# Deeper gather and scatter pipeline in the edge phase of a GNN residual-norm kernel: ring depths, scatter lag, buffer layout and the semaphore counts that go with them

A Trainium2 kernel in raw Bass, reviewed for correctness before it was run.

## The reference

~~~python
import numpy as np
import jax
import jax.numpy as jnp
def _softmax(x, axis=-1):
    return jax.nn.softmax(x, axis=axis)
def _gelu(x):
    return jax.nn.gelu(x, approximate=True)
def _silu(x):
    return jax.nn.silu(x)
def _sigmoid(x):
    return jax.nn.sigmoid(x)
def _layernorm(x, axis=-1, eps=1e-05):
    m = jnp.mean(x, axis=axis, keepdims=True)
    v = jnp.var(x, axis=axis, keepdims=True)
    return (x - m) / jnp.sqrt(v + eps)
def _scatter_add(tgt, idx, src, axis=0):
    return tgt.at[idx].add(src)
def _segment_sum(src, seg, n):
    return jax.ops.segment_sum(src, seg, n)
kernel_name = 'mk_gnn_resnorm_d1_gnn_r64_caf647'
def setup_inputs(seed: int=0):
    np.random.seed(seed)
    _w = jnp.asarray
    def _rec_inputs():
        import jax
        import jax.numpy as jnp
        _gk = jax.random.key(seed)
        x = -0.0007083 + 1.001 * jax.random.normal(jax.random.fold_in(_gk, 1), (100000, 48), jnp.float32)
        src = jax.random.randint(jax.random.fold_in(_gk, 2), (25000,), 0, 100000, jnp.int32)
        dst = jax.random.randint(jax.random.fold_in(_gk, 3), (25000,), 0, 100000, jnp.int32)
        _o = jnp.argsort(dst, stable=True)
        src = src[_o]
        dst = dst[_o]
        edge_attr_40 = jax.random.uniform(jax.random.fold_in(_gk, 12), (25000, 40), jnp.float32, 0.0, 1)
        edge_weight = jax.random.uniform(jax.random.fold_in(_gk, 14), (25000,), jnp.float32, 0.0, 6.99999)
        node_type_119 = jax.random.randint(jax.random.fold_in(_gk, 15), (100000,), 0, 119, jnp.int32)
        node_vec = jax.random.uniform(jax.random.fold_in(_gk, 16), (100000,), jnp.float32, 0.0, 1.49999)
        return (x, src, dst, edge_attr_40, edge_weight, node_type_119, node_vec)
    x, src, dst, edge_attr_40, edge_weight, node_type_119, node_vec = _rec_inputs()
    def _L0_gnn_setup():
        import jax, jax.numpy as jnp
        import numpy as np
        CUTOFF = 6.0
        LN_EPS = 1e-05
        key = jax.random.key(seed)
        ks = jax.random.split(key, 16)
        N, E, H, R, NEL, G = (50000, 12500, 48, 40, 119, 32)
        inp = {'h': jax.random.normal(ks[0], (N, H), jnp.float32), 'edge_index': jax.random.randint(ks[1], (2, E), 0, N, jnp.int64), 'edge_attr': jax.random.uniform(ks[2], (E, R), jnp.float32), 'distances': jax.random.uniform(ks[3], (E,), jnp.float32) * 7.0, 'atom_z': jax.random.randint(ks[4], (N,), 0, NEL, jnp.int64), 'node_mult': jax.random.uniform(ks[5], (N,), jnp.float32) + 0.5, 'batch': jnp.zeros((N,), jnp.int64), 'W1': jax.random.normal(ks[6], (H, R), jnp.float32) / np.sqrt(R), 'b1': jax.random.normal(ks[7], (H,), jnp.float32) * 0.01, 'W2': jax.random.normal(ks[8], (H, H), jnp.float32) / np.sqrt(H), 'b2': jax.random.normal(ks[9], (H,), jnp.float32) * 0.01, 'emb': jax.random.normal(ks[10], (NEL, G), jnp.float32) * 0.01, 'adaptW': jax.random.normal(ks[11], (G, G), jnp.float32) * 0.01, 'gamma': jnp.ones((H,), jnp.float32), 'beta': jnp.zeros((H,), jnp.float32)}
        return inp
    _L0_gnn_all = _L0_gnn_setup()
    _L0_gnn_in = {k: v for k, v in _L0_gnn_all.items() if k in ('W1', 'b1', 'W2', 'b2', 'emb', 'adaptW', 'gamma', 'beta')}
    del _L0_gnn_all
    return {'x': x, 'src': src, 'dst': dst, 'edge_attr_40': edge_attr_40, 'edge_weight': edge_weight, 'node_type_119': node_type_119, 'node_vec': node_vec, 'L0_gnn_W1': _L0_gnn_in['W1'], 'L0_gnn_b1': _L0_gnn_in['b1'], 'L0_gnn_W2': _L0_gnn_in['W2'], 'L0_gnn_b2': _L0_gnn_in['b2'], 'L0_gnn_emb': _L0_gnn_in['emb'], 'L0_gnn_adaptW': _L0_gnn_in['adaptW'], 'L0_gnn_gamma': _L0_gnn_in['gamma'], 'L0_gnn_beta': _L0_gnn_in['beta']}
def reference(x, src, dst, edge_attr_40, edge_weight, node_type_119, node_vec, L0_gnn_W1, L0_gnn_b1, L0_gnn_W2, L0_gnn_b2, L0_gnn_emb, L0_gnn_adaptW, L0_gnn_gamma, L0_gnn_beta):
    import jax
    import jax.numpy as jnp
    def _L0_gnn_ref(h, edge_index, edge_attr, distances, atom_z, node_mult, batch, W1, b1, W2, b2, emb, adaptW, gamma, beta):
        import jax, jax.numpy as jnp
        import numpy as np
        CUTOFF = 6.0
        LN_EPS = 1e-05
        src, dst = (edge_index[0], edge_index[1])
        N = h.shape[0]
        gate = jax.nn.silu(edge_attr @ W1.T + b1) @ W2.T + b2
        ei = emb[atom_z[src]]
        ej = emb[atom_z[dst]]
        adapt_logit = jnp.sum(ei * (ej @ adaptW.T), axis=-1, keepdims=True)
        gate = gate + adapt_logit
        cw = jnp.where(distances < CUTOFF, 0.5 * (jnp.cos(jnp.pi * distances / CUTOFF) + 1.0), 0.0)
        mj = node_mult[dst]
        msg = gate * h[dst] * (cw * mj)[:, None]
        agg = jax.ops.segment_sum(msg, src, num_segments=N)
        tot = jax.ops.segment_sum(mj, src, num_segments=N)
        agg = agg / jnp.clip(tot, 1e-08, None)[:, None]
        x = h + agg
        mu = jnp.mean(x, axis=-1, keepdims=True)
        var = jnp.mean(jnp.square(x - mu), axis=-1, keepdims=True)
        return (x - mu) / jnp.sqrt(var + LN_EPS) * gamma + beta
    edge_index = jnp.stack([src, dst])
    batch0 = jnp.zeros((100000,), jnp.int32)
    x = _layernorm(x + _L0_gnn_ref(x, edge_index, edge_attr_40, edge_weight, node_type_119, node_vec, batch0, L0_gnn_W1, L0_gnn_b1, L0_gnn_W2, L0_gnn_b2, L0_gnn_emb, L0_gnn_adaptW, L0_gnn_gamma, L0_gnn_beta), axis=-1)
    return x
_drawn_inputs = setup_inputs
def setup_inputs(seed=0):
    import zlib
    import numpy as np
    out = dict(_drawn_inputs(seed))
    spreads = {'L0_gnn_gamma': (1.0, 0.2), 'L0_gnn_beta': (0.0, 0.1)}
    factors = {'node_vec': 64.0,
     'L0_gnn_b1': 64.0,
     'L0_gnn_b2': 45.691,
     'L0_gnn_emb': 64.0,
     'L0_gnn_adaptW': 64.0}
    for name, (base, spread) in spreads.items():
        noise = np.random.default_rng([zlib.crc32(name.encode()), seed]).standard_normal(out[name].shape)
        drawn = base * np.exp(spread * noise) if base else spread * noise
        out[name] = jnp.asarray(drawn.astype(out[name].dtype))
    for name, factor in factors.items():
        out[name] = (out[name] * factor).astype(out[name].dtype)
    return out
~~~

## The kernel before

This version passed the check below.

Parts that the change does not touch are left out, as marked.

~~~python
from contextlib import ExitStack
import concourse.bass as bass
from concourse import mybir
ALU = mybir.AluOpType
ACT = mybir.ActivationFunctionType
BF16 = mybir.dt.bfloat16
F32 = mybir.dt.float32
I32 = mybir.dt.int32
AX_X = mybir.AxisListType.X
P = 128
N = 100000
H = 48
E = 25000
R_ATTR = 40
NZ = 119
G = 32
CUTOFF = 6.0
EPS = 1e-5
TOT_MIN = 1e-8
C = 4
EC = C * P
A = 2
B = C // A
NCH = -(-E // EC)
EPAD = NCH * EC
NT = NCH * C
RING = 4
PEEL = RING + 1
assert (NCH - PEEL) % RING == 0
W = H + 2
S = H + 1
TRASH = N
LOADS = 11
PAD_ROW = N + 2 * P
SUM_J = 784
SUM_ROWS = P * SUM_J
CLEAR_J = 28
CLEAR_REP = 1
assert SUM_ROWS > PAD_ROW and SUM_J % (CLEAR_J * CLEAR_REP) == 0
ZK = 4
ZR = ZK * P
ZW = -(-N // ZR)
NJ = N // P
REST = N - NJ * P
XJ = NJ + 1
CJ = 17
CA = 10
TRING = 4
NST = XJ // CJ
TPEEL = 6
assert (NST - TPEEL) % TRING == 0
ARENA = 14096
BK = 65
assert NST * CJ == XJ
XLOOP = (NCH - PEEL) * CJ
SET_PHASE = 10
SET_VTS = 39
SET_TOTAL = 45
TRAIL = 7
OA, OB, OC = 2, 9, 12
SPLIT = ((0, CA), (CA, CJ))
LAST = 6
def gnn_resnorm(nc, x, table, src_row, cols, src_col, weight, attr, z_rows, z_before, w1, b1, w2, emb_t, adapt_t,
                gamma, beta, out):
    sums = nc.dram_tensor("sums", (SUM_ROWS, S), F32, kind="Internal").ap()
    ctx = ExitStack()
    with ctx:
        def sb(name, shape, dt):
            return ctx.enter_context(nc.sbuf_tensor(name, shape, dt))
        def sem(name):
            return ctx.enter_context(nc.semaphore(name))
        def bank(name):
            return ctx.enter_context(nc.psum_tensor(name, [P, 512], F32))
        xc = sb("xc", [P, XJ, H], F32)
        arena = sb("arena", [P, ARENA], F32)
        at = [0]
        def carve(n, dt=F32, parts=P):
            size = n if dt != BF16 else -(-n // 2)
            at[0] += size
            assert at[0] <= ARENA
            a = arena[0:parts, at[0] - size:at[0]]
            return (a if dt == F32 else a.bitcast(dt))[:, 0:n]
        def carve3(j, k, dt=F32, parts=P):
            return carve(j * k, dt, parts).rearrange("p (j k) -> p j k", k=k)
        row = [carve(EC, I32) for _ in range(RING)]
        att = [carve(B * P, parts=A * R_ATTR) for _ in range(RING)]
        hid = carve(B * P, parts=A * H + 1)
        clear = carve(CLEAR_J * S)
        over = at[0]
        mask = [carve(2 * 3 * P) for _ in range(2)]
        end = at[0]
        at[0] = over
        wt, ph, tf = carve(NT), carve(NT), carve(NT)
        ti = carve(NT, I32)
        assert at[0] <= end
        at[0] = end
        over = at[0]
        above = [carve3(ZK, EC, BF16) for _ in range(2)]
        apart = carve(EC, BF16)
        onehot = carve(EC, BF16)
        gated = carve3(C, H)
        end = at[0]
        at[0] = over
        z_own, z_bef = carve3(ZK, ZW, I32), carve3(ZK, ZW, I32)
        assert at[0] <= end
        at[0] = end
        col = [carve(C, I32) for _ in range(RING)]
        tg = [carve3(C, W) for _ in range(RING)]
        idx = [carve(C, I32) for _ in range(RING)]
        zb = carve(C, BF16)
        msg = carve3(C, H)
        rhs = carve3(C, S)
        agg = [carve3(C, S) for _ in range(2)]
        wj_a, wb_a = carve(C), carve(C)
        cnt, moved, adapt, z2 = carve(C), carve(C), carve(C), carve(C)
        picked = carve3(C, NZ, BF16)
        found = carve3(C, ZW, BF16)
        msum = carve3(C, 1)
        xsum = carve3(2 * CJ, 1)
        srci = carve(NT, I32)
        srcf, trash, cw, zcol = carve(NT), carve(NT), carve(NT), carve(NT)
        zdiff = carve3(ZK, ZW, BF16)
        tri = carve(2 * P)
        ident = carve(P, BF16)
        lane = carve(1)
        flip = carve(ZK)
        edge = carve(ZK)
        types = carve(NZ)
        nodes = carve(ZW)
        w1s = carve(A * H, parts=A * R_ATTR)
        b1s = carve(1, parts=A * H)
        w2s = carve(A * H, parts=A * H + 1)
        embs, vts = carve(NZ, parts=G), carve(NZ, parts=G)
        adps = carve(G, parts=G)
        pair = [carve(NZ, BF16, parts=NZ) for _ in range(3)]
        prest = carve(NZ, parts=NZ)
        edge_end = at[0]
        at[0] = 0
        agg_t = [carve3(CJ, S) for _ in range(TRING)]
        y_t = [carve3(CJ, H) for _ in range(TRING)]
        z_t = [carve3(CJ, H) for _ in range(TRING)]
        sq1 = carve3(CJ, H)
        sq2 = carve3(CJ, H)
        gam = sb("gam", [P, 1, H], F32)
        bet = sb("bet", [P, 1, H], F32)
# ... lines 146 to 155 left out
        rs1 = [sb(f"rs1_{n}", [P, CJ, 1], F32) for n in range(2)]
        rs2 = [sb(f"rs2_{n}", [P, CJ, 1], F32) for n in range(TRING)]
        bet_part = sb("bet_part", [P, 1, H], BF16)
        vsum = [sb(f"vsum{n}", [P, CJ, 1], F32) for n in range(2)]
        ps = [ctx.enter_context(nc.psum_tensor(f"ps{n}", [P, 2, 512], F32)) for n in range(4)]
        p_type, p_hid = ps[0][:, 0, :], ps[0][:, 1, :]
        p_gate, p_pair = ps[1][:, 0, :], ps[1][:, 1, :]
        p_agg = ps[2][:, 0, :]
        p_look = [ps[3][:, n, :] for n in range(2)]
        p_z = ps
        s_w = sem("s_w")
        s_x = sem("s_x")
        s_xp = [sem(f"s_xp{r}") for r in range(RING)]
        s_clear = sem("s_clear")
        s_zero = sem("s_zero")
        s_col = [sem(f"s_col{r}") for r in range(RING)]
        s_row = [sem(f"s_row{r}") for r in range(RING)]
        s_tg = [sem(f"s_tg{r}") for r in range(RING)]
        s_sc = sem("s_sc")
        s_pool = sem("s_pool")
        s_pe = sem("s_pe")
        s_cst = sem("s_cst")
        s_xpad = sem("s_xpad")
        s_set = sem("s_set")
        s_vt = sem("s_vt")
        s_pair0 = sem("s_pair0")
        s_sin = sem("s_sin")
        s_ab = sem("s_ab")
        s_apart = sem("s_apart")
        s_look = sem("s_look")
# ... lines 186 to 190 left out
        s_ad = sem("s_ad")
        s_g1 = sem("s_g1")
        s_si = sem("s_si")
        s_g2 = sem("s_g2")
        s_wj = sem("s_wj")
        s_wb = sem("s_wb")
        s_gp = sem("s_gp")
        s_mask = sem("s_mask")
        s_moved = sem("s_moved")
        s_idx = sem("s_idx")
# ... lines 201 to 212 left out
        block = ctx.enter_context(nc.Block())
        def chunks(eng, body, start=PEEL, end=NCH):
            for c in range(start):
                body(c, c)
            assert start >= PEEL - 1 and (end - start) % RING == 0
            with eng.Fori(0, (end - start) // RING) as i:
                for k in range(RING):
                    body(i * RING + (start + k), start + k)
        def nth(c, first, ring, each):
            if isinstance(c, int):
                return (c // ring + 1) * each
            return (c - first % ring) * (each // ring) + each
        def row_z(q, a, b):
            n = int(a >= CA)
            return p_z[q][:, n, (a - n * CA) * H:(b - n * CA) * H].rearrange("p (j k) -> p j k", k=H)
        def turns(eng, body):
            for n in range(TPEEL):
                body(n, n, lambda lag, n=n: n >= lag)
            with eng.Fori(0, (NST - TPEEL) // TRING) as i:
                for k in range(TRING):
                    body(i * TRING + (TPEEL + k), TPEEL + k, lambda lag: True)
            for n in range(NST, NST + LAST):
                body(n, n, lambda lag, n=n: n - lag < NST)
        @block.sync
        def _(sp):
            x_v = x[0:NJ * P, :].rearrange("(p j) c -> p j c", p=P)
            for r in range(TRING):
                sp.sem_inc(s_out[r], 16)
            def load(m, f, ahead=True):
                if ahead:
                    r = f % RING
                    if f >= RING:
                        sp.wait_ge(s_tg[r], nth(m, f, RING, 64) - 64)
                    sp.dma_start(col[r][:, :], cols[bass.ds(m, 1)].rearrange("a p k -> (a p) k")).then_inc(s_col[r], 16)
                if f >= 1:
                    c, r = m - 1, (f - 1) % RING
                    if f > RING:
                        sp.wait_ge(s_mask, c - (RING - 1))
                        sp.wait_ge(s_ab, c - (RING - 1))
                        sp.wait_ge(s_g1, c - (RING - 1))
                    sp.dma_start(row[r][:, :], src_row[bass.ds(c, 1), :].partition_broadcast(P).rearrange("p a k -> p (a k)")).then_inc(s_row[r], 16)
                    sp.dma_start(att[r], attr[bass.ds(c, 1)].rearrange("a r k -> (a r) k")).then_inc(s_row[r], 16)
                if f == PEEL - 1:
                    sp.wait_ge(s_xpad, 1)
                    sp.dma_start(xc[:, XLOOP:NJ, :], x_v[:, XLOOP:NJ, :]).then_inc(s_x, 16)
                    sp.dma_start(xc[0:REST, NJ, :], x[NJ * P:N, :]).then_inc(s_x, 16)
                if ahead and f >= PEEL:
                    lo = (m - PEEL) * CJ
                    sp.dma_start(xc[:, bass.ds(lo, CJ), :], x_v[:, bass.ds(lo, CJ), :]).then_inc(s_xp[f % RING], 16)
            chunks(sp, load)
            load(NCH, NCH, ahead=False)
            sums_v = sums[0:NJ * P, :].rearrange("(p j) c -> p j c", p=P)
            out_v = out[0:NJ * P, :].rearrange("(p j) c -> p j c", p=P)
            sp.wait_ge(s_sc, NCH * 64)
            sp.wait_ge(s_gp, NCH)
            sp.wait_ge(s_ag, NCH)
            def fetch(k, f):
                q = f % TRING
                if f >= TRING:
                    sp.wait_ge(s_t, k - (TRING - 1))
                for a, b in ((0, CJ // 2), (CJ // 2, CJ)):
                    sp.dma_start(agg_t[q][:, a:b, :], sums_v[:, bass.ds(k * CJ + a, b - a), :]).then_inc(s_agg[q], 16)
            def store(k, f):
                sp.wait_ge(s_o, k + 1)
                sp.wait_ge(s_op, k + 1)
                sp.dma_start(out_v[:, bass.ds(k * CJ, CJ), :], z_t[f % TRING]).then_inc(s_out[f % TRING], 16)
            first = TRAIL + 2
            for k in range(first):
                fetch(k, k)
                if k >= TRAIL:
                    store(k - TRAIL, k - TRAIL)
            last = NST - 1
            assert (last - first) % TRING == 0
            with sp.Fori(0, (last - first) // TRING) as i:
                for k in range(TRING):
                    fetch(i * TRING + (first + k), first + k)
                    store(i * TRING + (first + k - TRAIL), first + k - TRAIL)
            q = last % TRING
            sp.wait_ge(s_t, last - (TRING - 1))
            sp.dma_start(agg_t[q][:, 0:CJ - 1, :], sums_v[:, last * CJ:NJ, :]).then_inc(s_agg[q], 16)
            sp.dma_start(agg_t[q][0:REST, CJ - 1, :], sums[NJ * P:N, :]).then_inc(s_agg[q], 16)
            for k in range(last - TRAIL, last):
                store(k, k)
            sp.wait_ge(s_o, NST)
            sp.wait_ge(s_op, NST)
            sp.dma_start(out_v[:, last * CJ:NJ, :], z_t[q][:, 0:CJ - 1, :]).then_inc(s_out[q], 16)
            sp.dma_start(out[NJ * P:N, :], z_t[q][0:REST, CJ - 1, :]).then_inc(s_out[q], 16)
            for r in range(TRING):
                sp.wait_ge(s_out[r], 16 * (1 + len(range(r, NST, TRING)) + (r == q)))
        @block.gpsimd
        def _(pool):
# ... lines 304 to 306 left out
            nc.gpsimd.iota(lane[:, :], [[0, 1]], base=0, channel_multiplier=-1,
                           allow_small_or_imprecise_dtypes=True).then_inc(s_cst, 1)
            nc.gpsimd.iota(types[:, :], [[2, NZ]], base=0, channel_multiplier=0,
                           allow_small_or_imprecise_dtypes=True).then_inc(s_cst, 1)
            nc.gpsimd.iota(trash[:, :].rearrange("p (g b) -> p g b", b=2), [[0, NT // 2], [P, 2]], base=TRASH,
                           channel_multiplier=1, allow_small_or_imprecise_dtypes=True).then_inc(s_cst, 1)
            nc.gpsimd.iota(nodes[:, :], [[1, ZW]], base=0, channel_multiplier=0,
                           allow_small_or_imprecise_dtypes=True).then_inc(s_cst, 1)
            nc.gpsimd.iota(edge[:, :], [[-P * ZW, ZK]], base=0, channel_multiplier=-ZW,
                           allow_small_or_imprecise_dtypes=True).then_inc(s_cst, 1)
            nc.gpsimd.memset(flip[:, :], -1.0).then_inc(s_cst, 1)
            nc.gpsimd.memset(identf[:, :], 0.0).then_inc(s_cst, 1)
# ... lines 319 to 330 left out
                                    base=0, pattern=[[-1, P]], channel_multiplier=1).then_inc(s_cst, 1)
            def gather(c, f, ts):
                r = f % RING
                if 0 in ts:
                    pool.wait_ge(s_col[r], nth(c, f, RING, 16))
                    if f >= RING:
                        pool.wait_ge(s_msg, c - (RING - 1))
                pool.sem_inc(s_pool, 1)
                for t in ts:
                    pool.indirect_dma_start(tg[r][:, t, :], None, table, bass.IndirectOffsetOnAxis(
                        ap=col[r][:, t:t + 1], axis=0)).then_inc(s_tg[r], 16)
            def scatter(c, f, g):
                r, q = f % RING, f % 2
                if g == 0:
                    pool.wait_ge(s_ev, c + 1)
                    pool.wait_ge(s_idx, c + 1)
                if not (f == 0 and g == 0):
                    pool.wait_ge(s_sc, c * 64 + 32 * g)
                else:
                    pool.wait_ge(s_zero, 16 * (SUM_J // (CLEAR_J * CLEAR_REP)))
                pool.sem_inc(s_pool, 1)
                for t in (2 * g, 2 * g + 1):
                    pool.indirect_dma_start(sums, bass.IndirectOffsetOnAxis(ap=idx[r][:, t:t + 1], axis=0),
                                            agg[q][:, t, :], None, compute_op=ALU.add).then_inc(s_sc, 16)
            LAG = 4
            def turn(c, f):
                gather(c, f, (0, 1))
                if f >= LAG:
                    scatter(c - LAG, f - LAG, 0)
                gather(c, f, (2, 3))
                if f >= LAG:
                    scatter(c - LAG, f - LAG, 1)
            chunks(pool, turn)
            for c in range(NCH - LAG, NCH):
                scatter(c, c, 0)
                scatter(c, c, 1)
            def turn_t(n, f, on):
# ... lines 368 to 382 left out
                    nc.gpsimd.tensor_tensor(y_t[q], y_t[q], gam[:, :, :].broadcast_to([P, CJ, H]), ALU.mult).then_inc(s_v, 1)
            turns(pool, turn_t)
        @block.scalar
        def _(act):
            big = CLEAR_J * CLEAR_REP
            zeros = clear.rearrange("p (a k) -> p a k", a=1).broadcast_to([P, CLEAR_REP, CLEAR_J * S])
            def zero(n):
                act.dma_start(sums.rearrange("(p j) c -> p (j c)", p=P)[:, n * big * S:(n + 1) * big * S].rearrange(
                    "p (a k) -> p a k", a=CLEAR_REP), zeros).then_inc(s_zero, 16)
            act.dma_start(srci[:, :], src_col).then_inc(s_w, 16)
            act.dma_start(wt[:, :], weight).then_inc(s_w, 16)
            act.wait_ge(s_clear, 1)
            for n in range(2):
                zero(n)
            act.dma_start(embs[:, :], emb_t).then_inc(s_w, 16)
            act.dma_start(adps[:, :], adapt_t).then_inc(s_w, 16)
            act.dma_start(z_own, z_rows).then_inc(s_w, 16)
            act.dma_start(z_bef, z_before).then_inc(s_w, 16)
            act.dma_start(w1s[:, :], w1).then_inc(s_w, 16)
            act.dma_start(b1s[:, :], b1).then_inc(s_w, 16)
            act.dma_start(w2s[:, :], w2).then_inc(s_w, 16)
            act.dma_start(gam[:, 0, :], gamma.partition_broadcast(P).rearrange("p a k -> p (a k)")).then_inc(s_w, 16)
            act.dma_start(bet[:, 0, :], beta.partition_broadcast(P).rearrange("p a k -> p (a k)")).then_inc(s_w, 16)
            for n in range(2, SUM_J // big):
                zero(n)
            act.wait_ge(s_set, SET_PHASE)
            nc.scalar.activation(tf[:, :], ph[:, :], ACT.Sin, scale=6.283185).then_inc(s_sin, 1)
            act.wait_ge(s_w, 16 * LOADS)
            act.wait_ge(s_set, SET_TOTAL)
            def compare(c, f, ks):
                if 0 in ks:
                    act.wait_ge(s_row[f % RING], nth(c, f, RING, 32))
                    if f >= 2:
                        act.wait_ge(s_look, 2 * (c - 1))
                for k in ks:
                    last = nc.scalar.activation(above[f % 2][:, k, :], row[f % RING], ACT.Sign, bias=edge[:, k:k + 1])
                if ZK - 1 in ks:
                    last.then_inc(s_ab, 1)
            def one_hot(c, f):
                act.wait_ge(s_bc, c + 1)
                nc.scalar.activation(apart, p_type[:, 0:EC], ACT.Abs, bias=lane).then_inc(s_apart, 1)
                act.wait_ge(s_apart, c + 1)
                if f >= 1:
                    act.wait_ge(s_aa, c)
                nc.scalar.activation(onehot, apart, ACT.Relu, scale=-1.0, bias=1.0).then_inc(s_oh, 1)
            def layer(c, f):
                act.wait_ge(s_g1, c + 1)
                if f >= 1:
                    act.wait_ge(s_g2, c)
                nc.scalar.activation(hid[0:A * H, :], p_hid[0:A * H, 0:B * P], ACT.Silu, bias=b1s).then_inc(s_si, 1)
            def gates(c, f):
                act.wait_ge(s_g2, c + 1)
                act.wait_ge(s_wb, c + 1)
                if f >= 1:
                    act.wait_ge(s_m1, c)
                for t in range(C):
                    last = nc.scalar.activation(gated[:, t, :], p_gate[:, t * H:(t + 1) * H], ACT.Identity,
                                                scale=wj_a[:, t:t + 1], bias=wb_a[:, t:t + 1])
                last.then_inc(s_gp, 1)
            def evacuate(c, f):
                act.wait_ge(s_ag, c + 1)
                if f >= 2:
                    act.wait_ge(s_sc, (c - 1) * 64)
                nc.scalar.activation(agg[f % 2], p_agg[:, 0:C * S].rearrange("p (t k) -> p t k", k=S),
                                     ACT.Copy).then_inc(s_ev, 1)
            def turn(c, f, more=True):
                if more:
                    compare(c + 1, f + 1, (0, 1))
                    one_hot(c + 1, f + 1)
                    layer(c + 1, f + 1)
                    compare(c + 1, f + 1, (2,))
                gates(c, f)
                if f >= 1:
                    evacuate(c - 1, f - 1)
                if more:
                    compare(c + 1, f + 1, (3,))
            compare(0, 0, range(ZK))
            one_hot(0, 0)
            layer(0, 0)
            chunks(act, turn, PEEL - 1, NCH - 1)
            turn(NCH - 1, NCH - 1, more=False)
            evacuate(NCH - 1, NCH - 1)
            def scaled(k, f, a, b):
                q = f % TRING
# ... lines 467 to 469 left out
            def turn_t(n, f, on):
# ... lines 471 to 481 left out
                if on(2):
                    k = n - 2
                    act.wait_ge(s_s1, k + 1)
                    if f >= 3:
                        act.wait_ge(s_r1, k)
                    nc.scalar.activation(sd[0][:, :, :], ss[0][:, :, :], ACT.Sqrt, scale=1.0 / H, bias=eps[:, :]).then_inc(s_d1, 1)
                if on(6):
                    scaled(n - 6, f - 6, OA, OB)
                if on(5):
                    k = n - 5
                    act.wait_ge(s_s2, k + 1)
                    if f >= 6:
                        act.wait_ge(s_r2, k)
                    nc.scalar.activation(sd[1][:, :, :], ss[1][:, :, :], ACT.Sqrt, scale=1.0 / H, bias=eps[:, :]).then_inc(s_d2, 1)
                if on(6):
                    act.wait_ge(s_op, n - 5)
# ... lines 498 to 506 left out
        def _(dve):
# ... lines 508 to 512 left out
            V = nc.vector
            V.memset(xc[:, NJ, :], 0.0).then_inc(s_xpad, 1)
            link(V.memset(eps[:, :], EPS))
            link(V.memset(hid, 1.0))
# ... lines 517 to 524 left out
            link(V.tensor_tensor(ph[:, :], ph[:, :], tf[:, :], ALU.add))
            assert done[0] == SET_PHASE
            link(V.tensor_copy(srcf[:, :], srci[:, :]))
            dve.wait_ge(s_cst, 16)
# ... lines 529 to 536 left out
            link(V.tensor_tensor(zcol[:, :], zcol[:, :], ph[:, :], ALU.subtract))
            link(V.tensor_scalar(edge[:, :], edge[:, :], 0.5, None, ALU.add))
            for k in range(ZK):
                link(V.scalar_tensor_tensor(zdiff[:, k, :], z_bef[:, k, :], flip[:, k:k + 1], z_own[:, k, :], ALU.mult, ALU.add))
# ... lines 541 to 551 left out
            dve.wait_ge(s_vt, 1)
            link(V.tensor_copy(vts[:, :], p_hid[0:G, 0:NZ]))
            s_vts = done[0]
            dve.wait_ge(s_pair0, 1)
            link(V.tensor_copy(prest[:, :], p_pair[0:NZ, 0:NZ]))
            for n in range(3):
                link(V.tensor_copy(pair[n][:, :], prest[:, :]))
                if n < 2:
                    link(V.tensor_tensor(prest[:, :], prest[:, :], pair[n][:, :], ALU.subtract))
            assert done[0] == SET_TOTAL and s_vts == SET_VTS
            def partner(c, f):
                dve.wait_ge(s_tg[f % RING], nth(c, f, RING, 64))
                if f >= 1:
                    dve.wait_ge(s_bc, c)
                V.tensor_copy(zb, tg[f % RING][:, :, H + 1].bitcast(I32)).then_inc(s_zb, 1)
            def select(c, f, g):
                dve.wait_ge(s_look, c * 2 + (g + 1))
                for b in range(2):
                    t = 2 * g + b
                    last = V.scalar_tensor_tensor(found[:, t, :], nodes[:, :], zcol[:, bass.ds(c * C + t, 1)],
                                                  p_look[g][:, b * ZW:(b + 1) * ZW], ALU.is_equal, ALU.mult,
                                                  accum_out=z2[:, t:t + 1])
                last.then_inc(s_found, 1)
            def compare(c, f, g):
                q, r = f % 2, f % RING
                if g == 0:
                    dve.wait_ge(s_row[r], nth(c, f, RING, 32))
                    if f >= 2:
                        dve.wait_ge(s_ag, c - 1)
                    if f >= 1:
                        dve.wait_ge(s_moved, c)
                for b in range(2):
                    t = 2 * g + b
                    last = V.scalar_tensor_tensor(
                        mask[q][:, g * 3 * P + b * P:g * 3 * P + b * P + (b + 1) * P],
                        row[r][:, 2 * g * P:(2 * g + b + 1) * P], srcf[:, bass.ds(c * C + t, 1)],
                        tri[:, (1 - b) * P:2 * P], ALU.is_equal, ALU.mult, accum_out=cnt[:, t:t + 1])
                if g == 1:
                    last.then_inc(s_mask, 1)
            def chunk(c, f, more=True):
                r = f % RING
# ... lines 593 to 601 left out
                                                  p_pair[:, t * NZ:(t + 1) * NZ], ALU.is_equal, ALU.mult,
                                                  accum_out=adapt[:, t:t + 1])
                last.then_inc(s_ad, 1)
                if f >= 1:
                    dve.wait_ge(s_gp, c)
                V.tensor_tensor(wj_a[:, :], cw[:, bass.ds(c * C, C)], tg[r][:, :, H], ALU.mult).then_inc(s_wj, 1)
                dve.wait_ge(s_wj, c + 1)
                dve.wait_ge(s_ad, c + 1)
                V.tensor_tensor(wb_a[:, :], wj_a[:, :], adapt[:, :], ALU.mult).then_inc(s_wb, 1)
                piece = f >= PEEL - 1 and more
                if piece:
                    lo = (c - (PEEL - 1)) * CJ
                    dve.wait_ge(s_xp[(f + 1) % RING], (c - f) * (16 // RING) + 16)
                    V.reduce_sum(xsum[:, 0:CJ, :], xc[:, bass.ds(lo, CJ), :], axis=AX_X).then_inc(s_xs, 1)
                compare(c, f, 1)
                dve.wait_ge(s_mask, c + 1)
                V.scalar_tensor_tensor(moved[:, :], cnt[:, :], 1.5, trash[:, bass.ds(c * C, C)],
                                       ALU.is_gt, ALU.mult).then_inc(s_moved, 1)
                dve.wait_ge(s_gp, c + 1)
                V.tensor_tensor(msg[:, :, :], gated[:, :, :], tg[r][:, :, 0:H], ALU.mult).then_inc(s_m1, 1)
                dve.wait_ge(s_moved, c + 1)
                if f >= RING:
                    dve.wait_ge(s_sc, (c - (RING - 1)) * 64)
                V.tensor_tensor(idx[r][:, :], moved[:, :], srcf[:, bass.ds(c * C, C)], ALU.add).then_inc(s_idx, 1)
                if f >= 1:
                    dve.wait_ge(s_ag, c)
# ... lines 628 to 630 left out
                if piece:
                    dve.wait_ge(s_xs, c - (PEEL - 2))
                    V.scalar_tensor_tensor(xc[:, bass.ds(lo, CJ), :], xsum[:, 0:CJ, :].broadcast_to([P, CJ, H]), -1.0 / H,
                                           xc[:, bass.ds(lo, CJ), :], ALU.mult, ALU.add).then_inc(s_xd, 1)
                dve.wait_ge(s_m2, c + 1)
                V.scalar_tensor_tensor(rhs[:, :, 0:H], msum[:, :, :].broadcast_to([P, C, H]), -1.0 / H,
                                       msg[:, :, :], ALU.mult, ALU.add).then_inc(s_msg, 1)
            partner(0, 0)
            chunks(dve, chunk, PEEL - 1, NCH - 1)
            chunk(NCH - 1, NCH - 1, more=False)
            dve.wait_ge(s_x, 32)
            lo = XLOOP
            V.reduce_sum(xsum[:, :, :], xc[:, lo:XJ, :], axis=AX_X).then_inc(s_xs, 1)
            dve.wait_ge(s_xs, NCH - PEEL + 1)
            V.scalar_tensor_tensor(xc[:, lo:XJ, :], xsum[:, :, :].broadcast_to([P, XJ - lo, H]), -1.0 / H,
                                   xc[:, lo:XJ, :], ALU.mult, ALU.add).then_inc(s_xd, 1)
            def turn_t(n, f, on):
                if on(2):
# ... lines 649 to 671 left out
                if on(1):
                    k, q = n - 1, (f - 1) % TRING
                    dve.wait_ge(s_t, k + 1)
                    V.tensor_tensor(y_t[q], y_t[q], xc[:, bass.ds(k * CJ, CJ), :], ALU.add).then_inc(s_y, 1)
                if on(0):
                    r = f % TRING
                    dve.wait_ge(s_agg[r], nth(n, f, TRING, 32))
                    if f >= 1:
                        dve.wait_ge(s_rt, n)
                    V.tensor_scalar(rm[:, :, :], agg_t[r][:, :, H:S], TOT_MIN, None, ALU.max).then_inc(s_rm, 1)
                if on(5):
                    k, q = n - 5, (f - 5) % TRING
                    dve.wait_ge(s_d2, k + 1)
                    dve.wait_ge(s_out[q], nth(k, f - 5, TRING, 16))
                    V.reciprocal(rs2[q][:, :, :], sd[1][:, :, :]).then_inc(s_r2, 1)
                if on(0):
# ... lines 688 to 698 left out
        def _(pe):
            mm = nc.tensor.matmul
            pe.wait_ge(s_w, 16 * LOADS)
            mm(p_hid[0:G, 0:NZ], adps[:, :], embs[:, :], start=True, stop=True).then_inc(s_vt, 1)
            pe.wait_ge(s_set, SET_VTS)
            mm(p_pair[0:NZ, 0:NZ], vts[:, :], embs[:, :], start=True, stop=True).then_inc(s_pair0, 1)
            pe.wait_ge(s_set, SET_TOTAL)
            pe.wait_ge(s_cst, 16)
            def spread(c, f):
                pe.wait_ge(s_zb, c + 1)
                if f >= 1:
                    pe.wait_ge(s_apart, c)
                for t in range(C):
                    last = mm(p_type[:, t * P:(t + 1) * P], zb[:, t:t + 1].broadcast_to([P, P]), ident[:, :],
                              start=True, stop=True)
                last.then_inc(s_bc, 1)
            def layer1(c, f):
                pe.wait_ge(s_row[f % RING], nth(c, f, RING, 32))
                if f >= 1:
                    pe.wait_ge(s_si, c)
                pe.sem_inc(s_pe, 1)
                mm(p_hid[0:A * H, 0:B * P], w1s, att[f % RING], start=True, stop=True).then_inc(s_g1, 1)
            def pairs(c, f):
                pe.wait_ge(s_oh, c + 1)
                if f >= 1:
                    pe.wait_ge(s_ad, c)
                for t in range(C):
                    for n in range(3):
                        last = mm(p_pair[:, t * NZ:(t + 1) * NZ], onehot[0:NZ, t * P:(t + 1) * P], pair[n],
                                  start=(n == 0), stop=(n == 2))
                last.then_inc(s_aa, 1)
            def layer2(c, f):
                pe.wait_ge(s_si, c + 1)
                if f >= 1:
                    pe.wait_ge(s_gp, c)
                for b in range(B):
                    last = mm(p_gate[:, b * A * H:(b + 1) * A * H], hid[:, b * P:(b + 1) * P], w2s,
                              start=True, stop=True)
                last.then_inc(s_g2, 1)
            def lookup(c, f):
                pe.wait_ge(s_ab, c + 1)
                for g in range(2):
                    if f >= 1:
                        pe.wait_ge(s_found, 2 * c - (1 - g))
                    for b in range(2):
                        t = 2 * g + b
                        for k in range(ZK):
                            last = mm(p_look[g][:, b * ZW:(b + 1) * ZW], above[f % 2][:, k, t * P:(t + 1) * P],
                                      zdiff[:, k, :], start=(k == 0), stop=(k == ZK - 1))
                    last.then_inc(s_look, 1)
            def group(c, f):
                pe.wait_ge(s_msg, c + 1)
                if f >= 1:
                    pe.wait_ge(s_ev, c)
                mk = mask[f % 2]
                for g in range(2):
                    o = g * 3 * P
                    t = 2 * g
                    mm(p_agg[:, t * S:(t + 1) * S], mk[:, o:o + P], rhs[:, t, :], start=True, stop=False)
                    mm(p_agg[:, t * S:(t + 1) * S], mk[:, o + P:o + 2 * P], rhs[:, t + 1, :], start=False, stop=True)
                    last = mm(p_agg[:, (t + 1) * S:(t + 2) * S], mk[:, o + 2 * P:o + 3 * P], rhs[:, t + 1, :],
                              start=True, stop=True)
                last.then_inc(s_ag, 1)
            def turn(c, f, more=True):
                if more:
                    spread(c + 1, f + 1)
# ... lines 765 to 775 left out
            lookup(0, 0)
            chunks(pe, turn, PEEL - 1, NCH - 1)
            turn(NCH - 1, NCH - 1, more=False)
            group(NCH - 1, NCH - 1)
            def turn_t(n, f, on):
                if not on(4):
                    return
                k, q, h = n - 4, (f - 4) % TRING, (f - 4) % 2
                pe.wait_ge(s_out[q], nth(k, f - 4, TRING, 16))
                pe.sem_inc(s_pe, 1)
                for a, b in SPLIT:
                    mm(row_z(q, a, b), ones[:, :], bet_k[:, :, :].broadcast_to([BK, b - a, H]), start=True, stop=False)
                    mm(row_z(q, a, b), identf[:, :], xc[:, bass.ds(k * CJ + a, b - a), :], start=False, stop=False)
                pe.wait_ge(s_v, k + 1)
                pe.sem_inc(s_pe, 1)
                for a, b in SPLIT:
                    last = mm(row_z(q, a, b), identf[:, :], y_t[q][:, a:b, :], start=False, stop=False)
                last.then_inc(s_pv, 1)
                pe.wait_ge(s_vs, k + 1)
                pe.sem_inc(s_pe, 1)
                for a, b in SPLIT:
                    last = mm(row_z(q, a, b), mean_w[:, :], vsum[h][:, a:b, :].broadcast_to([P, b - a, H]), start=False, stop=True)
                last.then_inc(s_z, 1)
            turns(pe, turn_t)
def kernel(x, src, dst, edge_attr_40, edge_weight, node_type_119, node_vec, L0_gnn_W1, L0_gnn_b1, L0_gnn_W2, L0_gnn_b2,
           L0_gnn_emb, L0_gnn_adaptW, L0_gnn_gamma, L0_gnn_beta):
# ... lines 802 to 815 left out
    z_before = np.roll(z, 1, axis=0)
    w1 = np.zeros((A * R_ATTR, A * H), np.float32)
    w2 = np.zeros((A * H + 1, A * H), np.float32)
    for a in range(A):
        w1[a * R_ATTR:(a + 1) * R_ATTR, a * H:(a + 1) * H] = np.asarray(L0_gnn_W1).T
        w2[a * H:(a + 1) * H, a * H:(a + 1) * H] = np.asarray(L0_gnn_W2).T
        w2[A * H, a * H:(a + 1) * H] = np.asarray(L0_gnn_b2)
    arrays = {
# ... lines 824 to 834 left out
        "in_b1": np.tile(np.asarray(L0_gnn_b1), A).reshape(A * H, 1),
# ... lines 836 to 843 left out
    args = [nc.dram_tensor(k, a.shape, mybir.dt.from_np(a.dtype), kind="ExternalInput").ap() for k, a in arrays.items()]
    out = nc.dram_tensor("out", (N, H), F32, kind="ExternalOutput").ap()
# ... lines 846 to 849 left out
~~~

## The change

The edge phase gets twice as many gathers in flight. The ring for column indices, gathered rows and scatter indices grows from 4 to 8, and scatters trail gathers by 8 chunks. Edge rows and attributes stay on a ring of 4 named `ROWS`, and the evacuated sums move from 2 to 4 buffers, so that ScalarE waits less often on scatters. Room comes from a smaller zero-fill buffer and a slightly larger arena. The first eight index loads are issued up front, and the remainder of `x` is loaded after the edge loop.

~~~diff
--- before.py
+++ after.py
@@ -23,19 +23,20 @@
 B = C // A
 NCH = -(-E // EC)
 EPAD = NCH * EC
 NT = NCH * C
-RING = 4
+RING = 8
+ROWS = 4
 PEEL = RING + 1
-assert (NCH - PEEL) % RING == 0
+assert (NCH - PEEL) % RING == 0 and RING % ROWS == 0
 W = H + 2
 S = H + 1
 TRASH = N
 LOADS = 11
 PAD_ROW = N + 2 * P
 SUM_J = 784
 SUM_ROWS = P * SUM_J
-CLEAR_J = 28
+CLEAR_J = 14
 CLEAR_REP = 1
 assert SUM_ROWS > PAD_ROW and SUM_J % (CLEAR_J * CLEAR_REP) == 0
 ZK = 4
 ZR = ZK * P
@@ -48,9 +49,9 @@
 TRING = 4
 NST = XJ // CJ
 TPEEL = 6
 assert (NST - TPEEL) % TRING == 0
-ARENA = 14096
+ARENA = 14720
 BK = 65
 assert NST * CJ == XJ
 XLOOP = (NCH - PEEL) * CJ
 SET_PHASE = 10
@@ -81,10 +82,10 @@
             a = arena[0:parts, at[0] - size:at[0]]
             return (a if dt == F32 else a.bitcast(dt))[:, 0:n]
         def carve3(j, k, dt=F32, parts=P):
             return carve(j * k, dt, parts).rearrange("p (j k) -> p j k", k=k)
-        row = [carve(EC, I32) for _ in range(RING)]
-        att = [carve(B * P, parts=A * R_ATTR) for _ in range(RING)]
+        row = [carve(EC, I32) for _ in range(ROWS)]
+        att = [carve(B * P, parts=A * R_ATTR) for _ in range(ROWS)]
         hid = carve(B * P, parts=A * H + 1)
         clear = carve(CLEAR_J * S)
         over = at[0]
         mask = [carve(2 * 3 * P) for _ in range(2)]
@@ -109,15 +110,15 @@
         idx = [carve(C, I32) for _ in range(RING)]
         zb = carve(C, BF16)
         msg = carve3(C, H)
         rhs = carve3(C, S)
-        agg = [carve3(C, S) for _ in range(2)]
+        agg = [carve3(C, S) for _ in range(ROWS)]
         wj_a, wb_a = carve(C), carve(C)
         cnt, moved, adapt, z2 = carve(C), carve(C), carve(C), carve(C)
         picked = carve3(C, NZ, BF16)
         found = carve3(C, ZW, BF16)
         msum = carve3(C, 1)
-        xsum = carve3(2 * CJ, 1)
+        xsum = carve3(XJ - XLOOP, 1)
         srci = carve(NT, I32)
         srcf, trash, cw, zcol = carve(NT), carve(NT), carve(NT), carve(NT)
         zdiff = carve3(ZK, ZW, BF16)
         tri = carve(2 * P)
@@ -164,13 +165,13 @@
         p_look = [ps[3][:, n, :] for n in range(2)]
         p_z = ps
         s_w = sem("s_w")
         s_x = sem("s_x")
-        s_xp = [sem(f"s_xp{r}") for r in range(RING)]
+        s_xp = [sem(f"s_xp{r}") for r in range(ROWS)]
         s_clear = sem("s_clear")
         s_zero = sem("s_zero")
         s_col = [sem(f"s_col{r}") for r in range(RING)]
-        s_row = [sem(f"s_row{r}") for r in range(RING)]
+        s_row = [sem(f"s_row{r}") for r in range(ROWS)]
         s_tg = [sem(f"s_tg{r}") for r in range(RING)]
         s_sc = sem("s_sc")
         s_pool = sem("s_pool")
         s_pe = sem("s_pe")
@@ -237,31 +238,32 @@
         def _(sp):
             x_v = x[0:NJ * P, :].rearrange("(p j) c -> p j c", p=P)
             for r in range(TRING):
                 sp.sem_inc(s_out[r], 16)
+            def fetch_col(m, r):
+                sp.dma_start(col[r][:, :], cols[bass.ds(m, 1)].rearrange("a p k -> (a p) k")).then_inc(s_col[r], 16)
             def load(m, f, ahead=True):
-                if ahead:
-                    r = f % RING
-                    if f >= RING:
-                        sp.wait_ge(s_tg[r], nth(m, f, RING, 64) - 64)
-                    sp.dma_start(col[r][:, :], cols[bass.ds(m, 1)].rearrange("a p k -> (a p) k")).then_inc(s_col[r], 16)
-                if f >= 1:
-                    c, r = m - 1, (f - 1) % RING
-                    if f > RING:
-                        sp.wait_ge(s_mask, c - (RING - 1))
-                        sp.wait_ge(s_ab, c - (RING - 1))
-                        sp.wait_ge(s_g1, c - (RING - 1))
+                if ahead and f >= RING:
+                    sp.wait_ge(s_tg[f % RING], nth(m, f, RING, 64) - 64)
+                    fetch_col(m, f % RING)
+                if f >= 1:
+                    c, r = m - 1, (f - 1) % ROWS
+                    if f > ROWS:
+                        sp.wait_ge(s_mask, c - (ROWS - 1))
+                        sp.wait_ge(s_ab, c - (ROWS - 1))
+                        sp.wait_ge(s_g1, c - (ROWS - 1))
                     sp.dma_start(row[r][:, :], src_row[bass.ds(c, 1), :].partition_broadcast(P).rearrange("p a k -> p (a k)")).then_inc(s_row[r], 16)
                     sp.dma_start(att[r], attr[bass.ds(c, 1)].rearrange("a r k -> (a r) k")).then_inc(s_row[r], 16)
-                if f == PEEL - 1:
-                    sp.wait_ge(s_xpad, 1)
-                    sp.dma_start(xc[:, XLOOP:NJ, :], x_v[:, XLOOP:NJ, :]).then_inc(s_x, 16)
-                    sp.dma_start(xc[0:REST, NJ, :], x[NJ * P:N, :]).then_inc(s_x, 16)
                 if ahead and f >= PEEL:
                     lo = (m - PEEL) * CJ
-                    sp.dma_start(xc[:, bass.ds(lo, CJ), :], x_v[:, bass.ds(lo, CJ), :]).then_inc(s_xp[f % RING], 16)
+                    sp.dma_start(xc[:, bass.ds(lo, CJ), :], x_v[:, bass.ds(lo, CJ), :]).then_inc(s_xp[(f - PEEL) % ROWS], 16)
+            for r in range(RING):
+                fetch_col(r, r)
             chunks(sp, load)
             load(NCH, NCH, ahead=False)
+            sp.wait_ge(s_xpad, 1)
+            sp.dma_start(xc[:, XLOOP:NJ, :], x_v[:, XLOOP:NJ, :]).then_inc(s_x, 16)
+            sp.dma_start(xc[0:REST, NJ, :], x[NJ * P:N, :]).then_inc(s_x, 16)
             sums_v = sums[0:NJ * P, :].rearrange("(p j) c -> p j c", p=P)
             out_v = out[0:NJ * P, :].rearrange("(p j) c -> p j c", p=P)
             sp.wait_ge(s_sc, NCH * 64)
             sp.wait_ge(s_gp, NCH)
@@ -339,9 +341,9 @@
                 for t in ts:
                     pool.indirect_dma_start(tg[r][:, t, :], None, table, bass.IndirectOffsetOnAxis(
                         ap=col[r][:, t:t + 1], axis=0)).then_inc(s_tg[r], 16)
             def scatter(c, f, g):
-                r, q = f % RING, f % 2
+                r, q = f % RING, f % ROWS
                 if g == 0:
                     pool.wait_ge(s_ev, c + 1)
                     pool.wait_ge(s_idx, c + 1)
                 if not (f == 0 and g == 0):
@@ -351,9 +353,9 @@
                 pool.sem_inc(s_pool, 1)
                 for t in (2 * g, 2 * g + 1):
                     pool.indirect_dma_start(sums, bass.IndirectOffsetOnAxis(ap=idx[r][:, t:t + 1], axis=0),
                                             agg[q][:, t, :], None, compute_op=ALU.add).then_inc(s_sc, 16)
-            LAG = 4
+            LAG = RING
             def turn(c, f):
                 gather(c, f, (0, 1))
                 if f >= LAG:
                     scatter(c - LAG, f - LAG, 0)
@@ -391,9 +393,9 @@
                     "p (a k) -> p a k", a=CLEAR_REP), zeros).then_inc(s_zero, 16)
             act.dma_start(srci[:, :], src_col).then_inc(s_w, 16)
             act.dma_start(wt[:, :], weight).then_inc(s_w, 16)
             act.wait_ge(s_clear, 1)
-            for n in range(2):
+            for n in range(4):
                 zero(n)
             act.dma_start(embs[:, :], emb_t).then_inc(s_w, 16)
             act.dma_start(adps[:, :], adapt_t).then_inc(s_w, 16)
             act.dma_start(z_own, z_rows).then_inc(s_w, 16)
@@ -402,21 +404,21 @@
             act.dma_start(b1s[:, :], b1).then_inc(s_w, 16)
             act.dma_start(w2s[:, :], w2).then_inc(s_w, 16)
             act.dma_start(gam[:, 0, :], gamma.partition_broadcast(P).rearrange("p a k -> p (a k)")).then_inc(s_w, 16)
             act.dma_start(bet[:, 0, :], beta.partition_broadcast(P).rearrange("p a k -> p (a k)")).then_inc(s_w, 16)
-            for n in range(2, SUM_J // big):
+            for n in range(4, SUM_J // big):
                 zero(n)
             act.wait_ge(s_set, SET_PHASE)
             nc.scalar.activation(tf[:, :], ph[:, :], ACT.Sin, scale=6.283185).then_inc(s_sin, 1)
             act.wait_ge(s_w, 16 * LOADS)
             act.wait_ge(s_set, SET_TOTAL)
             def compare(c, f, ks):
                 if 0 in ks:
-                    act.wait_ge(s_row[f % RING], nth(c, f, RING, 32))
+                    act.wait_ge(s_row[f % ROWS], nth(c, f, ROWS, 32))
                     if f >= 2:
                         act.wait_ge(s_look, 2 * (c - 1))
                 for k in ks:
-                    last = nc.scalar.activation(above[f % 2][:, k, :], row[f % RING], ACT.Sign, bias=edge[:, k:k + 1])
+                    last = nc.scalar.activation(above[f % 2][:, k, :], row[f % ROWS], ACT.Sign, bias=edge[:, k:k + 1])
                 if ZK - 1 in ks:
                     last.then_inc(s_ab, 1)
             def one_hot(c, f):
                 act.wait_ge(s_bc, c + 1)
@@ -440,11 +442,11 @@
                                                 scale=wj_a[:, t:t + 1], bias=wb_a[:, t:t + 1])
                 last.then_inc(s_gp, 1)
             def evacuate(c, f):
                 act.wait_ge(s_ag, c + 1)
-                if f >= 2:
-                    act.wait_ge(s_sc, (c - 1) * 64)
-                nc.scalar.activation(agg[f % 2], p_agg[:, 0:C * S].rearrange("p (t k) -> p t k", k=S),
+                if f >= ROWS:
+                    act.wait_ge(s_sc, (c - (ROWS - 1)) * 64)
+                nc.scalar.activation(agg[f % ROWS], p_agg[:, 0:C * S].rearrange("p (t k) -> p t k", k=S),
                                      ACT.Copy).then_inc(s_ev, 1)
             def turn(c, f, more=True):
                 if more:
                     compare(c + 1, f + 1, (0, 1))
@@ -572,11 +574,11 @@
                                                   p_look[g][:, b * ZW:(b + 1) * ZW], ALU.is_equal, ALU.mult,
                                                   accum_out=z2[:, t:t + 1])
                 last.then_inc(s_found, 1)
             def compare(c, f, g):
-                q, r = f % 2, f % RING
+                q, r = f % 2, f % ROWS
                 if g == 0:
-                    dve.wait_ge(s_row[r], nth(c, f, RING, 32))
+                    dve.wait_ge(s_row[r], nth(c, f, ROWS, 32))
                     if f >= 2:
                         dve.wait_ge(s_ag, c - 1)
                     if f >= 1:
                         dve.wait_ge(s_moved, c)
@@ -610,9 +612,10 @@
                 V.tensor_tensor(wb_a[:, :], wj_a[:, :], adapt[:, :], ALU.mult).then_inc(s_wb, 1)
                 piece = f >= PEEL - 1 and more
                 if piece:
                     lo = (c - (PEEL - 1)) * CJ
-                    dve.wait_ge(s_xp[(f + 1) % RING], (c - f) * (16 // RING) + 16)
+                    first = f - (PEEL - 1)
+                    dve.wait_ge(s_xp[first % ROWS], (c - f) * (16 // ROWS) + 16 * (first // ROWS + 1))
                     V.reduce_sum(xsum[:, 0:CJ, :], xc[:, bass.ds(lo, CJ), :], axis=AX_X).then_inc(s_xs, 1)
                 compare(c, f, 1)
                 dve.wait_ge(s_mask, c + 1)
                 V.scalar_tensor_tensor(moved[:, :], cnt[:, :], 1.5, trash[:, bass.ds(c * C, C)],
@@ -712,13 +715,13 @@
                     last = mm(p_type[:, t * P:(t + 1) * P], zb[:, t:t + 1].broadcast_to([P, P]), ident[:, :],
                               start=True, stop=True)
                 last.then_inc(s_bc, 1)
             def layer1(c, f):
-                pe.wait_ge(s_row[f % RING], nth(c, f, RING, 32))
+                pe.wait_ge(s_row[f % ROWS], nth(c, f, ROWS, 32))
                 if f >= 1:
                     pe.wait_ge(s_si, c)
                 pe.sem_inc(s_pe, 1)
-                mm(p_hid[0:A * H, 0:B * P], w1s, att[f % RING], start=True, stop=True).then_inc(s_g1, 1)
+                mm(p_hid[0:A * H, 0:B * P], w1s, att[f % ROWS], start=True, stop=True).then_inc(s_g1, 1)
             def pairs(c, f):
                 pe.wait_ge(s_oh, c + 1)
                 if f >= 1:
                     pe.wait_ge(s_ad, c)
~~~

## The check

The check is the build for the chip, then a run in the instruction-level simulator with its race detector on. The run must end, and the outputs must be finite and agree with the reference within bounds. The ways it can end:

A. it passes
B. a data race: two accesses to the same memory (SBUF, PSUM or DRAM) that nothing orders, a PSUM bank conflict among them
C. a semaphore race: a wait that different increments can meet, or an increment or clear that is not ordered with a wait and can change what the wait sees
D. deadlock or hang: instructions wait on each other for ever, whether the build finds the cycle, the simulator stops, or the run times out
E. NaN or inf turns up in an output or on the way
F. wrong values: finite, but they differ from the reference by more than the check allows
G. a read of memory that was never written or still holds another tile's data, or an access out of bounds
H. the build refuses the kernel: no space, an operand or instruction that the hardware rules do not allow, or a check of the builder such as low-precision accumulation
I. the chip stops the program with an error

## The review, before the run

**Trip counts.** `NCH` = 49 and `PEEL` = 9, so 40 chunks run in 5 trips of 8. The engines that start at `PEEL - 1` cover 8..47 and then 48. `RING % ROWS == 0` keeps `f % ROWS` equal to the chunk number modulo 4 inside the loops.

**`nth` with two ring sizes.** For c = 9: ring 8, each 64 gives (9-1)*8+64 = 128. Ring 4, each 32 gives (9-1)*8+32 = 96. Ring 8, each 16 gives 32. All match the integer branch.

**`col` and `tg`.** Columns 0..7 load up front and 8..48 in `load`, after `s_tg` shows gather m-8 complete. Gather c waits for `s_msg` ≥ c-7, so chunk c-8 has left `tg`. Every waiter on `s_col` and `s_tg` has passed before the next increment. Safe.

**`row` and `att`.** `load` waits for `s_mask`, `s_ab` and `s_g1` at c-3, which is chunk c-4, the previous owner. Those are the three readers. Safe.

**`s_xp`, the subtlest count.** Piece p is loaded at m = p+9 on semaphore p%4. DVE waits in chunk p+8 for 32i + 16*(first//4+1), which equals 16*(p//4+1). Piece p+4 loads at m = p+13, after `s_mask` ≥ p+9. That increment comes from chunk p+8's `compare(c, f, 1)`, which follows the `s_xp` wait in DVE order. Two pieces therefore cannot jointly satisfy one wait. The margin is exact but sufficient.

**`agg` and `idx`.** `evacuate(c)` waits for `s_sc` ≥ (c-3)*64, meaning scatter c-4 is complete. The ring is 4 on both sides. `idx` is rewritten after (c-7)*64, meaning scatter c-8. Scatter pairs remain serialised, so multiples of 32 are exact.

**Deadlock, with lag 8 over only 4 `agg` buffers.**
- `evacuate(c)` needs scatter c-4, issued in Pool turn c+4 after the first half of gather c+4.
- That gather needs msg c-4 and column c+4.
- SP reaches column c+4 after row c+2, which needs mask, ab and g1 of chunk c-2.
- Mask c-2 needs ab c-2, which follows `evacuate(c-4)` in ACT order.
- Every edge points to earlier work, so there is no cycle. At the end, scatters 41..48 run outside the loop and release `evacuate(45)` onward.

**Late `x` load.** `XLOOP` = 680, leaving 102 columns, and `xsum` is now `XJ - XLOOP` = 102 wide. DVE waits for `s_x` ≥ 32, then for `s_xs` ≥ 41, which is 40 pieces plus one. `s_xpad` still precedes the DMA that overwrites the zeroed column.

**Clearing.** 784/14 = 56 DMAs, and the scatter wait is 16*56 = 896 by the same expression. `LOADS` = 11 is unchanged.

**Arena.** Summing the carves gives 14678 of 14720 words. The setup overlays fit: 784 words in 1536 for `mask`, and 1568 in 2704 for `above` and its neighbours. The early DMAs into `row`, `att`, `col` and `tg` touch no setup scratch.

**Tail overlay.** The tail buffers shown end at word 11492 and now land on `tg`, `idx`, `agg`, `picked` and part of `found`. The first tail DMA waits for all of `s_sc`, `s_gp` and `s_ag`, and the visible tail compute on the tail buffers follows `s_agg`. `xsum`, used by DVE outside that gate, now lies above the tail buffers shown. Safe.

**Numerics and PSUM.** The PSUM layout, matmul flags, arithmetic and scatter order are unchanged.

**Least trust: SBUF capacity.** `xc` takes 150144 bytes and the arena 58880, together 209024. The Trainium skill's SBUF page gives about 208 KiB usable, leaving about 3,800 for the small tensors. Those shown take about 1 KiB. The omitted ones, among them `identf`, `mean_w`, `ones`, `bet_k`, `ss` and `sd`, look like 2 to 2.4 KiB. That should fit with little to spare. Eight unrolled bodies also roughly double the loop expressions each engine evaluates, a smaller build risk.

Chances: A 80%, B 5%, C 3%, D 3%, E 0.5%, F 1.5%, G 1%, H 5.5%, I 0.5%.

Forecast: A

## The result

The version passed the check.

## Which parts matter

Each of these was run through the same check:

- the change without its part at lines 168 to 343 (from `s_xp = [sem(f"s_xp{r}") for r in range(RING)]`) of the kernel before: was refused by the build ("IndexError: list index out of range /   line 237, in gnn_resnorm: @block.sync /   line 263, in _: chunks(sp, load)")
- the change without its part at lines 414 to 446 (from `act.wait_ge(s_row[f % RING], nth(c, f, RING, 32))`) of the kernel before: was refused by the build ("IndexError: list index out of range /   line 464, in _: chunks(act, turn, PEEL - 1, NCH - 1) /   line 217, in chunks: body(c, c)")
- the change without its part at lines 576 to 720 (from `q, r = f % 2, f % RING`) of the kernel before: was refused by the build ("IndexError: list index out of range /   line 641, in _: chunks(dve, chunk, PEEL - 1, NCH - 1) /   line 217, in chunks: body(c, c)")

## Why

The change splits one ring into two sizes. Column indices, gathered rows and scatter indices use 8 slots. Row ids, attributes and evacuated sums use 4. It holds because every index modulus and every wait distance matches the length of its own list.

**Moduli against list lengths.** `row`, `att` and `s_row` have `ROWS` entries. Three runs with a part left out settle this point: the load part, the ScalarE part and the VectorE/TensorE part. Each was refused with "IndexError: list index out of range", because slot 4 of a four-entry list is reached in the unrolled chunks. These builds stopped before any instruction ran, so they say nothing about the waits.

**`row` and `att` reuse.** SP waits for `s_mask`, `s_ab` and `s_g1` at `c - (ROWS - 1)`. The mask compares, the Sign activations and the first matmul of chunk c-4 are then finished. With `RING - 1` kept there, slot c%4 could be overwritten while chunk c-4 still reads it (not run).

**`col` and `tg`.** Columns 0 to 7 are issued by `fetch_col(r, r)` before the loop. Columns 8 to 48 wait for `nth(m, f, RING, 64) - 64`, which is 64 at m = 8 and m = 9. Gather c waits for `s_msg` at c-7, so chunk c-8 no longer needs its `tg` slot. Without the up-front loop, gather 0 would wait on `s_col[0]`, while column 8 waits for gather 0 (not run).

**`s_xp`.** Piece p is posted on `s_xp[(f - PEEL) % ROWS]` and awaited in chunk p+8 on `s_xp[first % ROWS]`. The threshold `(c - f) * (16 // ROWS) + 16 * (first // ROWS + 1)` equals 16*(p//4 + 1). Piece p+4 is issued after `s_mask` reaches p+9, which chunk p+8 raises after its own `s_xp` wait. Posting on `f % ROWS` would shift the slot by one, since `PEEL` is 9 (not run).

**`agg`.** The scatter and the evacuation both use `f % ROWS`, and the evacuation waits for `(c - (ROWS - 1)) * 64`, meaning scatter c-4. A scatter left at `f % 2` would read chunk 0's slot for chunk 2. The first left-out run contains that line, but its build failed elsewhere.

**No cycle.** Scatter c-4 is issued in Pool turn c+4, after the first half of gather c+4. Column c+4 follows SP's wait for chunk c-2. The Sign work for chunk c-2 ends in ACT turn c-3, while `evacuate(c)` comes later in ACT order, in turn c+1. The VectorE and TensorE side also looks back: mask c-2 needs `s_ag` at c-3, hence group c-4, hence `evacuate(c-5)`. By the same count a lag of 12 would close the cycle, because SP would then need the Sign work of chunk c+2, which follows `evacuate(c)` (not run).

**Space.** The additions are 800 words of `tg`, 32 of `col` and `idx`, 392 of `agg` and 68 of `xsum`. `clear` gives back 686. The net is 606 words against 624 added to `ARENA`. `xsum` follows `XLOOP`: 782 - 680 = 102.

**Clearing.** There are 4 + 52 = 56 DMAs of 16, and the scatter's threshold uses the same constants, giving 896.

The pass covers these waits together. No run isolates the lag, the `agg` count, the `s_xp` threshold or the later load of `x`, and none measures speed.

## On a chip

The deeper ring lets up to about eight chunks of gathers be outstanding on the Pool queue, and the Trainium skill's page on debugging hangs lists too many descriptors for the SBUF carveout there as a cause of hangs; the occupancy on a chip is not shown. The accumulating scatters also rest on the `s_sc` wait between pairs, and on the two scatters of one pair naming different rows, as no wait lies between those two, since the skill's DMA page says an accumulate can lose a write that lands in between. Whether the change is faster on a chip is shown by nothing here.

## The review in hindsight

The forecast of A was right. The deciding steps were the count of both ring sizes through `nth`, the `s_xp` margin, and the walk from `evacuate(c)` through scatter c-4 back to `evacuate(c-4)`. The capacity worry, named as the place of least trust, was closed by the build.

There are two small flaws. The review gives the space under the second setup overlay as 2704 words; `above`, `apart`, `onehot` and `gated` come to 2048 + 256 + 256 + 192 = 2752. The conclusion is unaffected, since 1568 fits either way, and the total of 14678 is correct.

The sentence "Every edge points to earlier work, so there is no cycle" also rests on a walk that leaves out the path through `dve.wait_ge(s_ag, c - 1)` and `pe.wait_ge(s_ev, c)`. Following it gives `evacuate(c-5)`, so the conclusion stands.

## What to carry to other kernels

When one ring constant is split into two, list every buffer, semaphore list, modulus, wait distance and threshold that used the old name, and check each against the length of the list it indexes. A modulus too large for its list is refused at build once an unrolled body reaches the missing slot, as three runs here show; a modulus that is too small or a wait distance that is too loose gives no index error, so count both by hand. When a consumer's lag exceeds its buffer count, place the waiter and the releasing instruction in each engine's code order and follow every branch of the chain until it reaches strictly earlier work.
